# A change to a kernel

A Trainium2 kernel in raw Bass. Each change is traced through the code before it is run; then its result is given, and at the end why.

## The inputs

From the reference program:

~~~python
kernel_name = 'mk_hybrid_d2_jaxref_r8_54c0f6'
~~~

The reference program's inputs, by name, type and shape:

~~~text
L0_attn_a_x: float32 [4, 1024, 128]
L0_attn_a_Wqkv: float32 [128, 384]
L0_attn_a_bqkv: float32 [384]
L0_attn_a_Wo: float32 [128, 128]
L0_attn_a_bo: float32 [128]
L0_attn_b_Wqkv: float32 [128, 384]
L0_attn_b_bqkv: float32 [384]
L0_attn_b_r_sigma: float32 []
L0_attn_b_Wproj: float32 [128, 128]
L0_attn_b_bproj: float32 [128]
L0_ffn_W: float32 [8, 128, 128]
L0_ffn_b: float32 [8, 128]
L0_ffn_logits: float32 [8]
L0_ffn_u: float32 [8]
L1_attn_a_Wq: float32 [128, 128]
L1_attn_a_Wk: float32 [128, 128]
L1_attn_a_Wv: float32 [128, 128]
L1_attn_a_u: float32 [16, 8]
L1_attn_a_v: float32 [16, 8]
L1_attn_a_Wo: float32 [128, 128]
L1_attn_a_bo: float32 [128]
L1_attn_b_Wq: float32 [128, 128]
L1_attn_b_bq: float32 [128]
L1_attn_b_Wk: float32 [128, 128]
L1_attn_b_bk: float32 [128]
L1_attn_b_Wv: float32 [128, 128]
L1_attn_b_bv: float32 [128]
L1_attn_b_Wo: float32 [128, 128]
L1_attn_b_bo: float32 [128]
L1_ffn_weight: float32 [128, 128]
L1_ffn_disha: float32 [64, 128]
~~~

## The kernel

This version passes the check below. Parts that the changes do not touch are left out, as marked.

~~~python
from contextlib import ExitStack
from dataclasses import dataclass
import numpy as np
import concourse.bass as bass
from concourse import mybir
F32 = mybir.dt.float32
BF16 = mybir.dt.bfloat16
ALU = mybir.AluOpType
ACT = mybir.ActivationFunctionType
AX = mybir.AxisListType
B, T, C, H, D = 4, 1024, 128, 16, 8
P = 128
NT = T // P
HALF = 512
SLOTS = 4
STAGES = 4
MASKED, RBF, REL, ROPE = range(STAGES)
HEADS = B * H
# ... lines 19 to 24 left out
BASE = 6 * D
ROW = P // 2
VCOLS = D + 1
HCOLS = NT * VCOLS
# ... lines 29 to 48 left out
TURN_SLOT = [3, 0, 6, 5]
# ... lines 50 to 60 left out
class Round:
# ... lines 62 to 72 left out
    def turned(self):
        return self.maxes + min(self.turn + 1, len(self.qk))
def rounds():
    out, tick, exps, maxes, narrow = {}, 0, 0, 0, 0
    for n in range(-2, LAST):
        s = max(n, 0) // HEADS
        ahead = QK_UNITS[stage(n + 2)] if soft(n + 2) else []
        wide = s == RBF and not ahead
        kq = [] if n < 0 else NARROW_RBF if s == RBF and ahead else KQ_UNITS[s]
        turn = TURN_SLOT[stage(n + 1)] if soft(n + 1) else -1
        slots = max(len(kq), len(ahead))
# ... lines 84 to 89 left out
ROUNDS = rounds()
# ... lines 91 to 122 left out
INTERVALS = LAST // H
# ... lines 124 to 132 left out
def on_vector(j):
    return 0 <= j < INTERVALS and j // B == RBF
def normalised_by_scalar(j):
# ... lines 136 to 141 stand in the diff
    def later(self, tick, us):
        return tick + max(1, int(np.ceil(us / self.us)))
    def pool(self, name, tick, us):
        need = max(1, int(np.ceil(us / self.us)))
        while True:
            n = max(m for m in range(H * self.j, LAST) if ROUNDS[m].tick <= tick)
            rd, u = ROUNDS[n], tick - ROUNDS[n].tick
            first, end = (0, rd.slots) if rd.wide else (3, 8) if rd.s == MASKED else (4, rd.slots - 2)
# ... lines 150 to 152 left out
        self.taken.update(range(tick, tick + need))
        self.at[name] = tick
        return tick + need
# ... lines 156 to 161 stand in the diff
        return tick + 1
    def norm(self, j, i, w, tick, steps):
        if centred_by_pool(j):
            for k, us in enumerate((2.9, 2.8, 2.2, 2.9, 1.9)):
# ... lines 166 to 170 left out
        for t in range(NT):
            self.at["xn" + w, j, i, t] = tick + t * self.tiles
        return [tick + t * self.tiles + 2 for t in (3, 7)]
    def lay(self, j):
        at, i = self.at, j + 1
# ... lines 176 to 181 left out
        if i < INTERVALS:
            turned = self.norm(j, i, "a", base + 1, 1)
# ... lines 184 to 196 left out
        for f in late:
# ... lines 198 to 201 left out
            turned = self.norm(j, f, "f", end + 1, 1)
# ... lines 203 to 209 left out
        at = self.at
# ... lines 211 to 217 left out
        at, s = self.at, i // B
# ... lines 219 to 224 left out
        tick = ready
# ... lines 226 to 236 left out
        i, at = j + 1, self.at
# ... lines 238 to 259 left out
def plan():
# ... lines 261 to 264 left out
    p.idle(INTERVALS, ROUNDS[LAST - 1].tick + ROUNDS[LAST - 1].slots)
    return p
PLAN = plan()
AT, FILL = PLAN.at, PLAN.fill
def records_to(i):
    return 16 * sum(STORES[k // B] for k in range(i + 1))
def swaps_to(i):
# ... lines 272 to 277 stand in the diff
        self.due = next(pieces, None)
    def go(self, tick):
        while self.due is not None and self.due <= tick:
            self.due = next(self.pieces, None)
def build(nc, a, k, out):
# ... lines 283 to 286 left out
    heads_out = nc.dram_tensor("heads_out", [HEADS, P, 2 * P], F32, kind="Internal").ap()
    inverses = nc.dram_tensor("inverses", [2 * HALF // P // 2 * H, 2 * P], F32, kind="Internal").ap()
    ctx = ExitStack()
    with ctx:
        def sb(name, shape, dt=F32):
            return ctx.enter_context(nc.sbuf_tensor(name, shape, dt))
        def ps(name, shape):
            return ctx.enter_context(nc.psum_tensor(name, shape, F32))
# ... lines 295 to 301 left out
        values = sb("values", [P, 2, H * HCOLS + 24])
        after = sb("after", [P, SLOTS, HCOLS])
# ... lines 304 to 308 left out
        xn = sb("xn", [P, NT, C])
        xnT = sb("xnT", [P, T])
        proj = sb("proj", [P, 4, T])
# ... lines 312 to 314 left out
        norms = spare[:, 0:4 * HALF].bitcast(F32).rearrange("p (a t) -> p a t", a=2)
# ... lines 316 to 328 left out
        mparts = sb("mparts", [P, 2, 3, NT], BF16)
        mrow = sb("mrow", [3 * NT, P], BF16)
        zsc = sb("zsc", [P, B, NT, H])
# ... lines 332 to 336 left out
        heads_of = sb("heads_of", [P, H])
# ... lines 338 to 345 left out
        cols = sb("cols", [P, 16])
# ... lines 347 to 349 left out
        minus_sigma = sb("minus_sigma", [P, 2 * H])
# ... lines 351 to 353 left out
        hide_qk = sb("hide_qk", [P, 2, P], BF16)
        hide_kq = sb("hide_kq", [P, 2, P], BF16)
        low_seen = sb("low_seen", [P, 8 * P], BF16)
# ... lines 357 to 365 stand in the diff
        s_c1 = sem("s_c1")
        s_set = sem("s_set")
# ... lines 368 to 373 left out
        s_exp = sem("s_exp")
# ... lines 375 to 377 left out
        s_sm = sem("s_sm")
# ... lines 379 to 385 left out
        s_pf = sem("s_pf")
        s_pc = sem("s_pc")
        ln = {w: {n: sem(f"s_{w}_{n}") for n in ("stat", "aggr", "eps", "rstd", "xn")} for w in "fa"}
# ... lines 389 to 421 left out
        def bank_kq(rd, u):
            if rd.wide:
                y = 2 * (((rd.n - HEADS) * NT + u) % 3)
                return ring[:, y:y + 2]
            return ring[:, 3 + (rd.narrow + u) % 3]
        def probs_of(n, u):
            rd = ROUNDS[n]
            if rd.wide:
                y = 2 * (((n - HEADS) * NT + u) % 4)
                return probs[:, y:y + 2].rearrange("p a q -> p (a q)")
            return probs[:, (rd.narrow + u) % NBUF]
        def view(n):
            return values[:, (n // H) % 2, 0:H * HCOLS].rearrange("p (h t e) -> p t h e", t=NT, e=VCOLS)
        PROJECTED = {0: [[(0, 1)], [(1, 0)]], 1: [[(0, 2)], [(2, 3)]], 2: [[(1, 4), (2, 5)], [(0, None)]],
                     3: [[(1, 7)], [(0, 8)]]}
# ... lines 437 to 444 stand in the diff
            j = interval_of(f)
            if j + 1 < INTERVALS and f + 2 == j:
# ... lines 447 to 456 left out
        def soft_before(f):
            return sum(g // B != RBF for g in range(f))
        @block.sync
        def _(sp):
# ... lines 461 to 483 left out
            def load(n):
# ... lines 485 to 506 left out
                if s == REL:
                    j, h = n // H, n % H
                    sp.wait_ge(s_pc, FILL["fill", j - 1, j, "va", 1] + 1)
# ... lines 510 to 658 left out
            for rd in ROUNDS.values():
                for u in range(rd.slots):
                    if u == 0 and rd.n >= 0:
                        if rd.n:
                            sp.wait_ge(s_st, rd.exps)
# ... lines 664 to 685 left out
        def _(pe):
            def unit_kq(rd, u):
                n, s, slot = rd.n, rd.s, rd.n % SLOTS
                keys, qs = rowset(s)
                unit, e = rd.kq[u], rd.exps + u
                if u == 0:
# ... lines 692 to 694 left out
                        pe.wait_ge(s_ldm[slot], places_to(n))
                    if n % HEADS == 0:
                        pe.wait_ge(s_kc[s], 16 * SLOTS * (4, 1, 2, 1)[(RBF, MASKED, REL, ROPE).index(s)])
# ... lines 698 to 705 stand in the diff
                if rd.wide:
                    (kt, _, _, _), = unit
                    for h in range(2):
                        rows = slice(h * ROW, h * ROW + BASE + 6)
                        mm = pe.matmul(bank[:, h], keys[rows, slot, kt * P:(kt + 1) * P], qs[rows, slot, h * HALF:(h + 1) * HALF],
                                       start=True, stop=True)
                elif s == REL:
                    rows = slice(0, ROW + BASE + 3)
                    if upper(unit):
                        for i, (kt, qt, _, at) in enumerate(unit):
                            mm = pe.matmul(bank[:, at * P:(at + 1) * P], keys[rows, slot, kt * P:(kt + 1) * P],
                                           qst_up[rows, slot, qt * P:(qt + 1) * P], start=i == 0, stop=i == len(unit) - 1)
                    else:
# ... lines 719 to 722 left out
                        for qq, p0, p1 in ((qst_up, lo, cut), (qs, cut, hi)):
                            if p1 > p0:
                                mm = pe.matmul(bank[:, p0 - lo:p1 - lo], keys[rows, slot, kt * P:(kt + 1) * P],
                                               qq[rows, slot, p0:p1], start=p0 == lo, stop=p1 == hi and m1 <= m0)
                        if m1 > m0:
                            mm = pe.matmul(bank[:, m0 - lo:m1 - lo], identb[:, :], low_kq[:, m0 - first:m1 - first],
                                           start=False, stop=True)
                else:
                    rows = slice(ROW, ROW + BASE + (6 if s == RBF else 3))
                    half = slice(ROW, P)
                    for i, (kt, q0, nt, at) in enumerate(unit):
                        hidden = s == MASKED and q0 <= kt < q0 + nt
                        end = i == len(unit) - 1
                        mm = pe.matmul(bank[:, at * P:(at + nt) * P], keys[rows, slot, kt * P:(kt + 1) * P],
                                       qs[rows, slot, q0 * P:(q0 + nt) * P], start=i == 0, stop=end and not hidden)
                        if hidden:
                            c = (at + kt - q0) * P
                            for h in range(2):
                                mm = pe.matmul(bank[:, c:c + P], halves[half, h], hide_kq[half, h], start=False,
                                               stop=end and h == 1)
                mm.then_inc(s_st, 1)
            def unit_qk(rd, u):
# ... lines 745 to 747 left out
                unit = rd.qk[u]
                item = rd.maxes + u + (0 <= rd.turn < u)
                if u == 0:
# ... lines 751 to 763 stand in the diff
                        for i, (qt, kt, _, at) in enumerate(unit):
                            mm = pe.matmul(bank[:, at * P:(at + 1) * P], qst_up[rows, slot, qt * P:(qt + 1) * P],
                                           keys[rows, slot, kt * P:(kt + 1) * P], start=i == 0, stop=i == len(unit) - 1)
                    else:
# ... lines 768 to 770 left out
                        for qq, p0, p1 in ((qs, lo, cut), (qst_up, cut, hi)):
                            if p1 > p0:
                                mm = pe.matmul(bank[:, p0 - lo:p1 - lo], qq[rows, slot, qt * P:(qt + 1) * P],
                                               keys[rows, slot, p0:p1], start=p0 == lo, stop=p1 == hi)
                else:
                    rows, half = slice(0, BASE), slice(0, ROW)
                    for i, (qt, k0, nt, at) in enumerate(unit):
                        hidden = s == MASKED and k0 <= qt < k0 + nt
                        end = i == len(unit) - 1
                        mm = pe.matmul(bank[:, at * P:(at + nt) * P], qs[rows, slot, qt * P:(qt + 1) * P],
                                       keys[rows, slot, k0 * P:(k0 + nt) * P], start=i == 0, stop=end and not hidden)
                        if hidden:
                            c = (at + qt - k0) * P
                            for h in range(2):
                                mm = pe.matmul(bank[:, c:c + P], halves[half, h], hide_qk[half, h], start=False,
                                               stop=end and h == 1)
                mm.then_inc(s_s, 1)
            def unit_both(rd, u):
                n, m = rd.n, rd.n + 2
                e, item = rd.exps + u, rd.maxes + u + (0 <= rd.turn < u)
                (keys, qs), (keys_m, qs_m) = rowset(stage(n)), rowset(stage(m))
                if u == 0:
                    pe.wait_ge(s_ldm[n % SLOTS], places_to(n))
                    pe.wait_ge(s_ld[m % SLOTS], loads_to(m))
# ... lines 795 to 801 stand in the diff
                        end, hidden = i == len(rd.kq[u]) - 1, q0 <= kt < q0 + nt
                        c = (at + kt - q0) * P
                        mm = pe.matmul(scores[:, at * P:(at + nt) * P], keys[ROW:ROW + BASE + 3, n % SLOTS, kt * P:(kt + 1) * P],
# ... lines 805 to 812 stand in the diff
                        cm = (to + qt - k0) * P
                        mm = pe.matmul(tops[:, to * P:(to + mt) * P], qs_m[0:BASE, m % SLOTS, qt * P:(qt + 1) * P],
                                       keys_m[0:BASE, m % SLOTS, k0 * P:(k0 + mt) * P], start=i == 0, stop=end_m and not hidden_m)
                        if end_m and not hidden_m:
                            mm.then_inc(s_s, 1)
                    for h in range(2):
                        if i < len(rd.kq[u]) and hidden:
                            mm = pe.matmul(scores[:, c:c + P], halves[high, h], hide_kq[high, h], start=False, stop=end and h == 1)
                            if end and h == 1:
                                mm.then_inc(s_st, 1)
                        if i < len(rd.qk[u]) and hidden_m:
                            mm = pe.matmul(tops[:, cm:cm + P], halves[low, h], hide_qk[low, h], start=False, stop=end_m and h == 1)
                            if end_m and h == 1:
                                mm.then_inc(s_s, 1)
# ... lines 827 to 835 stand in the diff
                e, h = rd.exps + u, n % H
                pe.wait_ge(s_exp, e + 1)
                if u == 0:
                    if n:
                        pe.wait_ge(s_ev, n)
                    if h == 0:
                        j = n // H
                        pe.wait_ge(s_pc, FILL["fill", j - 1, j, "va", 1] + 1)
                src, final = probs_of(n, u), u == len(rd.kq) - 1
                if rd.s == REL and upper(rd.kq[u]):
                    pe.wait_ge(s_up, 2 * (n - REL * HEADS) + (2 if final else 1))
                if final and rd.s == REL:
                    pe.wait_ge(s_zv, n - REL * HEADS + 1)
# ... lines 849 to 853 left out
                for kt, qt, at in tiles:
# ... lines 855 to 859 left out
                    mm = pe.matmul(ppv[32 * g:32 * g + 32, c:c + P], values[:, (n // H) % 2, v:v + 32],
                                   src[:, at * P:(at + 1) * P], start=u == 0 and qt < 4, stop=last,
                                   tile_position=(0, 32 * g))
                mm.then_inc(s_pv, 1)
            def filled(name):
                if name[1] == INTERVALS and name[3] == "ff":
                    pe.wait_ge(s_pc, FILL[*name[:3], "tf", 1] + 1)
                elif name[1] == INTERVALS and name[3] == "wo":
# ... lines 868 to 873 stand in the diff
                    pe.wait_ge(s_pc, FILL["fill", -1, 0, "ta", name[4] % 2] + 1)
            def turn_norm(j, i, w, count, t):
                for h in range(2):
                    yield AT["fill", j, i, t, h]
                    filled(("fill", j, i, t, h))
                    bank = bank_of(("fill", j, i, t, h))
                    pe.wait_ge(ln[w]["xn"], NT * count + 4 * h + 4)
                    for n in range(4):
                        mm = pe.transpose(bank[:, n * P:(n + 1) * P], xn[:, 4 * h + n], ident[:, :])
                    mm.then_inc(s_pf, 1)
            def starts():
                for j in range(-1, INTERVALS - 1):
# ... lines 886 to 889 left out
                    for n, w in enumerate(ws):
                        for h in range(2):
                            name = ("fill", j, i, "pr", 2 * n + h)
                            yield AT[name]
                            filled(name)
                            pe.matmul(bank_of(name)[:, :], w, xnT[:, h * HALF:(h + 1) * HALF], start=True, stop=True).then_inc(s_pf, 1)
                    for h in range(2):
                        name = ("fill", j, i, "va", h)
                        yield AT[name]
                        filled(name)
                        bank = bank_of(name)
                        for t in range(4):
                            mm = pe.matmul(bank[:, t * P:(t + 1) * P], xnT[:, (4 * h + t) * P:(4 * h + t + 1) * P], wv[:, s],
                                           start=True, stop=True)
                        mm.then_inc(s_pf, 1)
                    if s == RBF:
                        name = ("fill", j, i, "nm", 0)
                        yield AT[name]
                        filled(name)
# ... lines 909 to 915 stand in the diff
                    if s == REL:
                        name = ("fill", j, i, "zs", 0)
                        yield AT[name]
# ... lines 919 to 925 stand in the diff
                for f in range(INTERVALS):
                    s, j = f // B, interval_of(f)
                    if j == INTERVALS:
                        yield AT["recip", j, f]
                        pe.wait_ge(s_rc, soft_before(f) + 1)
                        for g in range(4):
                            mm = pe.matmul(ring[:, 4 + g // 2, g % 2 * 2 * P:(g % 2 + 1) * 2 * P], spread[:, g], dens[:, :],
                                           start=True, stop=True)
                        mm.then_inc(s_bd, 1)
                    for h in range(2):
# ... lines 936 to 944 left out
                        for t in range(4):
                            g, c = seat(s, 4 * h + t)
                            q = 2 * P * g + c
                            mm = pe.matmul(bank_of(name)[:, t * P:(t + 1) * P], oT[:, q:q + P], wo[:, s], start=True, stop=True)
                        mm.then_inc(s_pf, 1)
                    yield from turn_norm(j, f, "f", f, "tf")
                    for h in range(2):
# ... lines 952 to 955 left out
                        for t in range(4):
                            mm = pe.matmul(bank_of(name)[:, t * P:(t + 1) * P], xnT[:, (4 * h + t) * P:(4 * h + t + 1) * P], wf[:, s // 2],
                                           start=True, stop=True)
                        mm.then_inc(s_pf, 1)
# ... lines 960 to 991 left out
        def _(act):
            def take_out(n):
# ... lines 994 to 996 left out
                if n == REL * HEADS:
                    act.wait_ge(s_ev, n)
                nc.scalar.activation(osb[:, n % SLOTS], ppv[:, 0:2 * P], ACT.Copy).then_inc(s_ev, 1)
            def exponential(rd, u):
                e = rd.exps + u
                act.wait_ge(s_st, e + 1)
                back = 3 if rd.wide or rd.s == RBF and ROUNDS[rd.n - 1].wide and u < NBUF else NBUF - 1
                if e > back:
                    act.wait_ge(s_pv, e - back)
                src = bank_kq(rd, u)
                if rd.wide:
                    src = src.rearrange("p a q -> p (a q)")
                nc.scalar.activation(probs_of(rd.n, u), src, ACT.Exp, scale=1.0 if rd.s == RBF else SCALE).then_inc(s_exp, 1)
            def normalise(j, i, w, b, earlier):
                for t in range(NT):
                    yield AT["xn" + w, j, i, t]
                    if t == 0:
                        act.wait_ge(ln[w]["rstd"], i + 1)
                        act.wait_ge(s_pf, FILL[earlier] + 1)
                    if centred_by_pool(j):
                        nc.scalar.activation(xn[:, t], xn[:, t], ACT.Identity, scale=rstd[:, 1, t:t + 1]).then_inc(ln[w]["xn"], 1)
                        continue
                    nc.scalar.activation(xn[:, t], x[:, b, t], ACT.Identity, scale=rstd[:, 1, t:t + 1], bias=shift[:, 1, t:t + 1])\
                        .then_inc(ln[w]["xn"], 1)
            def turned_norm(j, i, t):
                for h in range(2):
                    yield AT["take", j, i, t, h]
                    act.wait_ge(s_pf, FILL["fill", j, i, t, h] + 1)
                    nc.scalar.activation(xnT[:, h * HALF:(h + 1) * HALF], bank_of(("fill", j, i, t, h))[:, :], ACT.Copy).then_inc(s_pc, 1)
            def starts():
                for j in range(-1, INTERVALS - 1):
                    i = j + 1
                    s = i // B
                    if on_vector(j):
                        continue
                    if normalised_by_scalar(j):
                        yield from normalise(j, i, "a", i % B, xn_before_start(i))
                    yield from turned_norm(j, i, "ta")
                    for n, targets in enumerate(PROJECTED[s]):
                        for h in range(2):
                            yield AT["take", j, i, "pr", 2 * n + h]
# ... lines 1038 to 1045 left out
                            act.wait_ge(s_pf, FILL["fill", j, i, "pr", 2 * n + h] + 1)
                            bank = bank_of(("fill", j, i, "pr", 2 * n + h))
                            for slot, col in targets:
                                o = proj[:, slot, h * HALF:(h + 1) * HALF] if i else parts[:, n, 0, h * HALF:(h + 1) * HALF]
                                if col is None:
                                    ins = nc.scalar.activation(o, bank[:, :], ACT.Copy)
                                else:
                                    ins = nc.scalar.activation(o, bank[:, :], ACT.Identity, bias=cols[:, col:col + 1])
                            ins.then_inc(s_pc, 1)
                    if i == 0:
                        for n in range(2):
                            act.wait_ge(s_q0, 2 * n + 2)
                            nc.scalar.activation(parts[:, n, 1], work[:, n], ACT.Copy).then_inc(s_a0, 1)
                        act.wait_ge(s_q0, 6)
                        for e in range(6):
                            act.dma_start(records_q[0:EARLY, e * D:(e + 1) * D], parts[0:EARLY * D, 1, QPARTS6[e]]).then_inc(s_r0, 16)
# ... lines 1062 to 1074 stand in the diff
                    if on_vector(j):
                        continue
                    if j == INTERVALS:
# ... lines 1078 to 1080 left out
                        act.wait_ge(s_pf, FILL["fill", interval_of(f - 1), f - 1, "wo", 1] + 1)
# ... lines 1082 to 1084 left out
                    if normalised_by_scalar(j):
# ... lines 1086 to 1088 left out
            nc.scalar.activation(warm[:, :], half_pow[:, 0:1], ACT.Copy)
            act.wait_ge(s_x[0], 16)
            for dst, src in [(t[:, 1], a["L0_attn_b_Wqkv"][:, n * C:(n + 1) * C]) for n, t in enumerate((wq, wk, wv))] + \
# ... lines 1092 to 1112 left out
            for rd in ROUNDS.values():
                if rd.n == REL_WORK:
                    act.wait_ge(s_c2, NC2[0])
                for u in range(rd.slots):
# ... lines 1117 to 1120 left out
                    if u == rd.slots // 2 and soft(rd.n + 1) and stage(rd.n + 1) == REL:
                        m = rd.n + 1 - REL * HEADS
# ... lines 1123 to 1130 left out
        @block.vector
        def _(dve):
            def maxima(rd, u):
# ... lines 1134 to 1140 stand in the diff
                    for qt, _, _, at in unit:
                        to = 2 * NT + qt
                        ins = dve.tensor_tensor_reduce(seen[:, item % 3, at * P:(at + 1) * P], bank[:, at * P:(at + 1) * P], up_seen[:, :],
                                                       1.0, 3.0 * BIG, ALU.add, ALU.max, mx[:, slot, to:to + 1])
                    ins.then_inc(s_sm, 1)
                elif len(unit) == 2 and unit[0][2] == unit[1][2]:
                    to, end = unit[0][0], NT + unit[1][0]
                    dve.tensor_reduce(mx[:, slot, to:end + 1:end - to], bank[:, :].rearrange("p (t q) -> p t q", t=2), AX.X, ALU.max)\
                        .then_inc(s_sm, 1)
                elif stage(n) == REL and -4 < unit[0][1] - unit[0][0] < 2:
                    (qt, k0, _, _), = unit
                    first = (3 + k0 - qt) * P
                    dve.wait_ge(s_sm, item - 2)
                    dve.tensor_tensor_reduce(seen[:, item % 3], bank[:, :], low_seen[:, first:first + HALF], 1.0, 3.0 * BIG, ALU.add, ALU.max,
                                             mx[:, slot, (k0 >= 4) * NT + qt:(k0 >= 4) * NT + qt + 1]).then_inc(s_sm, 1)
                else:
                    for qt, k0, nt, at in unit:
                        to = (k0 >= 4) * NT + qt
                        ins = dve.tensor_reduce(mx[:, slot, to:to + 1], bank[:, at * P:(at + nt) * P], AX.X, ALU.max)
                    ins.then_inc(s_sm, 1)
            def take_out(n):
                dve.wait_ge(s_pv, exps_to(n))
                dve.wait_ge(s_os[n % SLOTS], 16 * (n // SLOTS))
                if n == RBF * HEADS:
                    dve.wait_ge(s_ev, n)
                dve.tensor_copy(osb[:, n % SLOTS], ppv[:, 0:2 * P]).then_inc(s_ev, 1)
            def row_max(rd):
                n = rd.n + 2
                columns = COLUMNS[stage(n)]
                dve.wait_ge(s_sm, rd.maxes + len(rd.qk) + (rd.turn >= 0))
                if stage(n) == REL:
                    dve.wait_ge(s_zc, n - REL * HEADS + 1)
                dve.tensor_reduce(mall[:, n % HEADS // H, n % H], mx[:, n % SLOTS, 0:columns * NT].rearrange("p (a t) -> p t a", a=columns),
                                  AX.X, ALU.max).then_inc(s_mf, 1)
            def copy_max(rd):
                m = rd.n + 1
                dve.wait_ge(s_s, rd.turned() + 1)
# ... lines 1178 to 1184 stand in the diff
                    yield AT[*name, t]
                    if t == 0 and w == "a" and count:
                        dve.wait_ge(ln["f"]["xn"], NT * max(0, count - 3))
                    if t == 0 and w == "f":
                        dve.wait_ge(ln["a"]["xn"], NT * min(INTERVALS, interval_of(count) + 2))
# ... lines 1190 to 1194 left out
            def normalise(j, i, w, b, earlier):
                for t in range(NT):
                    yield AT["xn" + w, j, i, t]
                    if t == 0:
                        dve.wait_ge(ln[w]["rstd"], i + 1)
                        if earlier is not None:
                            dve.wait_ge(s_pf, FILL[earlier] + 1)
                    dve.tensor_scalar(xn[:, t], x[:, b, t], meanvar[:, t, 0:1], rstd[:, 1, t:t + 1], ALU.subtract, ALU.mult)\
                        .then_inc(ln[w]["xn"], 1)
            def turned_norm(j, i, t):
# ... lines 1205 to 1211 stand in the diff
                        yield AT["take", j, i, "pr", 2 * n + h]
                        if n == 0 and h == 0:
# ... lines 1214 to 1225 stand in the diff
                    i = j + 1
                    s, b = i // B, i % B
                    if not centred_by_pool(j):
# ... lines 1229 to 1234 left out
                    if not normalised_by_scalar(j):
# ... lines 1236 to 1241 left out
                    if s == RBF:
                        yield AT["square", j, i]
                        dve.wait_ge(s_pc, FILL["fill", j, i, "pr", 3] + 1)
                        dve.tensor_tensor(work[:, 0], proj[:, 0], proj[:, 0], ALU.mult).then_inc(s_sq, 1)
                        dve.tensor_tensor(work[:, 1], proj[:, 2], proj[:, 2], ALU.mult).then_inc(s_sq, 1)
                    if s == REL and on_vector(j):
                        for h in range(2):
# ... lines 1249 to 1255 stand in the diff
                        for n, ((slot, col),) in enumerate(PROJECTED[s]):
                            for h in range(2):
                                name, half = ("fill", j, i, "pr", 2 * n + h), slice(h * HALF, (h + 1) * HALF)
                                dve.wait_ge(s_pc, FILL[name] + 1)
                                dve.scalar_tensor_tensor(out=work[:, n, half], in0=bank_of(name)[:, :], scalar=cols[:, col:col + 1],
                                                         in1=parts[:, n, 0, half], op0=ALU.add, op1=ALU.subtract).then_inc(s_q0, 1)
# ... lines 1262 to 1266 left out
                    if s != REL:
                        for h in range(2):
                            yield AT["take", j, i, "va", h]
                            dve.wait_ge(s_pf, FILL["fill", j, i, "va", h] + 1)
                            dve.tensor_tensor(view(H * i)[:, 4 * h:4 * h + 4, :, 0:D],
                                              bank_of(("fill", j, i, "va", h))[:, :].rearrange("p (t h d) -> p t h d", t=4, h=H),
                                              bv[:, s].rearrange("p (h d) -> p h d", h=H).unsqueeze(1).to_broadcast([P, 4, H, D]),
                                              ALU.add).then_inc(s_pc, 1)
# ... lines 1275 to 1285 stand in the diff
                    s, b, j = f // B, f % B, interval_of(f)
                    xb = x[:, b]
                    if s != RBF:
# ... lines 1289 to 1291 left out
                    if j == INTERVALS:
                        dve.wait_ge(s_bd, 1)
                        dve.wait_ge(s_ot, 64 * (f + 1))
                        for g in range(2):
                            q = slice(g * HALF, (g + 1) * HALF)
                            dve.tensor_tensor(oT[:, q], ring[:, 4 + g], oT[:, q], ALU.mult).then_inc(s_od, 1)
                    for h in range(2):
                        name = ("fill", j, f, "wo", h)
                        yield AT["take", *name[1:]]
                        dve.wait_ge(s_xb, f + 1)
                        dve.wait_ge(s_pf, FILL[name] + 1)
                        dve.tensor_tensor(xb[:, 4 * h:4 * h + 4], bank_of(name)[:, :].rearrange("p (t c) -> p t c", t=4),
                                          xb[:, 4 * h:4 * h + 4], ALU.add).then_inc(s_pc, 1)
                        if j == INTERVALS:
                            dve.wait_ge(s_pc, FILL[name] + 1)
                            yield from statistics(("statf", j, f), "f", f, b, 4 * h, 4 * h + 4 + h)
                    if j < INTERVALS and not centred_by_pool(j):
                        yield AT["statf", j, f, 0]
                        dve.wait_ge(s_pc, FILL["fill", j, f, "wo", 1] + 1)
# ... lines 1311 to 1315 left out
                    for h in range(2):
# ... lines 1317 to 1319 left out
                        dve.wait_ge(s_pf, FILL["fill", j, f, "ff", h] + 1)
                        dve.tensor_tensor(xb[:, 4 * h:4 * h + 4], bank_of(("fill", j, f, "ff", h))[:, :].rearrange("p (t c) -> p t c", t=4),
                                          xb[:, 4 * h:4 * h + 4], ALU.add).then_inc(s_pc, 1)
                    dve.wait_ge(s_pc, FILL["fill", j, f, "ff", 1] + 1)
                    dve.sem_inc(s_fx, 2)
            def choose():
# ... lines 1326 to 1328 left out
                dve.tensor_tensor(wf[:, 1], wf[:, 1], wadd[:, :], ALU.add).then_inc(s_wf, 1)
                dve.tensor_scalar(sig2[:, 1:2], sig2[:, 0:1], 2.0, None, ALU.mult).then_inc(s_pick, 1)
                dve.wait_ge(s_pick, 11)
                dve.tensor_scalar(minus_sigma[:, :], neghalf[:, :], sig2[:, 1:2], None, ALU.mult).then_inc(s_pick, 1)
                dve.tensor_scalar(wf[:, 0], wcand[:, 0], pick[:, 11, 0:1], None, ALU.mult).then_inc(s_pick, 1)
                dve.tensor_scalar(bff[:, :], bcand[:, 0], pick[:, 11, 0:1], None, ALU.mult).then_inc(s_pick, 1)
                for e in range(1, NOPS):
                    yield ROUNDS[H + 1].tick + 2 * e
                    dve.wait_ge(s_pick, 12 + 2 * e)
                    for dst, src in ((wf[:, 0], wcand[:, e]), (bff[:, :], bcand[:, e])):
                        ins = dve.scalar_tensor_tensor(out=dst, in0=src, scalar=pick[:, 11, e:e + 1], in1=dst, op0=ALU.mult,
                                                       op1=ALU.add).then_inc(s_pick, 1)
# ... lines 1341 to 1350 left out
            dve.tensor_reduce(pick[:, 7, 0:1], pick[:, 6], AX.X, ALU.add).then_inc(s_pick, 1)
# ... lines 1352 to 1382 left out
        def _(pool):
# ... lines 1384 to 1474 left out
            def starts():
                for j in range(-1, INTERVALS - 1):
# ... lines 1477 to 1513 left out
                    K, Q, X, Y = (proj[:, e] for e in range(4))
# ... lines 1515 to 1637 left out
    wide = np.arange(P + 1)
# ... lines 1639 to 1681 left out
~~~

## The check

Each version is built for the chip and then run in the instruction-level simulator with its race detector on. The run must end, and the outputs must be finite and agree with the reference within bounds. A version can fail by a data race, a semaphore race, a deadlock, NaN or inf, wrong values, a read of memory that it has not written, or a refusal by the build. The simulator fills memory that was never written with NaN and refuses most reads of bytes that still belong to an earlier tile. The race detector takes semaphore waits and drains, with what follows from them, as order. Queue order serves between TensorE's matmuls and transposes, except in the row-tile case below; on another engine it does not order a compute instruction's write after an earlier compute instruction's read, whatever the distance. It also counts as data races, when nothing orders them, two engines on one PSUM bank and 32-partition quadrant, reads included; two matmuls from different row tiles of one tiling mode into one bank and quadrant; and two Pool instructions in which different Q7 cores both read or both write the same 16 partitions, the cores being counted from each operand's start partition. A wait on an engine's compute instruction covers its earlier compute instructions. Most reads of SBUF or PSUM bytes last written under another tensor's name are refused, padding included.

## Change 1, to the kernel above

~~~diff
--- before.py
+++ after.py
@@ -136,6 +136,7 @@
     return 0 <= j < INTERVALS and j // B in (MASKED, ROPE)
 def centred_by_pool(j):
     return ROPE * B <= j < INTERVALS
+WIDE_ENDS = ROUNDS[HEADS].tick, ROUNDS[2 * HEADS - 2].tick
 class Plan:
     def __init__(self):
         self.at, self.fill = {}, {}
@@ -156,6 +157,7 @@
     def bank(self, name, tick):
         self.fill[("fill", *name)] = len(self.fill)
         tick = max(tick, self.free)
+        tick += tick + 1 in WIDE_ENDS
         self.at[("fill", *name)] = tick
         self.at[("take", *name)] = tick + 1
         self.free = tick + self.apart
@@ -272,6 +274,23 @@
     return 16 * sum(SWAPS[k // B] for k in range(i + 1))
 def pool_ops_to(i):
     return sum(POOL_OPS[k // B] for k in range(1, i))
+def turns():
+    due = {AT[name]: name for name in FILL if 0 <= name[1] < INTERVALS}
+    order = []
+    for rd in ROUNDS.values():
+        for u in range(rd.slots):
+            if u < len(rd.qk):
+                order.append(rd.maxes + u + (0 <= rd.turn < u))
+            if u == rd.turn:
+                order.append(rd.turned())
+            if not rd.wide and rd.tick + u in due:
+                order.append(due[rd.tick + u])
+    return order
+TURNS = turns()
+PLACE_OF = {who: at for at, who in enumerate(TURNS)}
+SHARED = (0, 1, 2, 6)
+def fills_to(tick):
+    return sum(AT[name] < tick for name in FILL)
 class Steps:
     def __init__(self, pieces):
         self.pieces = pieces
@@ -357,9 +376,8 @@
         seen = sb("seen", [P, 3, HALF])
         low_kq = sb("low_kq", [P, P + 1], BF16)
         up_seen = sb("up_seen", [P, P], BF16)
-        ring = ps("ring", [P, 6, HALF])
+        ring = ps("ring", [P, 7, HALF])
         ppv = ps("ppv", [P, HALF])
-        pm = ps("pm", [P, HALF])
         s_x = [sem(f"s_x{i}") for i in range(B)]
         s_c0 = sem("s_c0")
         s_ck = sem("s_ck")
@@ -437,8 +455,18 @@
         def bank_of(name):
             if name[1] == INTERVALS:
                 return ring[:, {"wo": 0, "tf": 2, "ff": 0}[name[3]] + name[4]]
-            k = FILL[name] % 7
-            return pm if name[1] >= 0 or k == 0 else ring[:, k - 1]
+            if name[1] < 0:
+                return ring[:, (FILL[name] - 1) % 7]
+            return shared(name) if name in PLACE_OF else ring[:, 6]
+        def shared(who):
+            return ring[:, SHARED[PLACE_OF[who] % len(SHARED)]]
+        def left(who):
+            at = PLACE_OF[who] - len(SHARED)
+            if at < 0:
+                return s_pc, FILL["fill", -1, 0, "va", 1] + 1
+            if TURNS[at] in FILL:
+                return s_pc, FILL[TURNS[at]] + 1
+            return s_sm, TURNS[at] + 1
         def xn_before_start(i):
             return ("fill", i - 2, i - 4, "tf", 1) if i >= 4 else ("fill", i - 2, i - 1, "ta", 1)
         def xn_before_finish(f):
@@ -698,8 +726,10 @@
                 if rd.wide and n == RBF * HEADS and u < 3:
                     pe.wait_ge(s_sm, rd.maxes)
                     pe.wait_ge(s_exp, rd.exps)
+                    pe.wait_ge(s_pc, fills_to(rd.tick))
                 elif s == RBF and not rd.wide and ROUNDS[n - 1].wide and u < 3:
                     pe.wait_ge(s_exp, rd.exps)
+                    pe.wait_ge(s_pc, fills_to(rd.tick))
                 elif e >= 3:
                     pe.wait_ge(s_exp, e - 2)
                 bank = bank_kq(rd, u)
@@ -751,13 +781,8 @@
                     pe.wait_ge(s_ld[slot], loads_to(n))
                     if n % HEADS == 0:
                         pe.wait_ge(s_kc[s], 16 * SLOTS * (4, 1, 2, 1)[(RBF, MASKED, REL, ROPE).index(s)])
-                if item >= 3:
-                    pe.wait_ge(s_sm, item - 2)
-                else:
-                    pe.wait_ge(s_pc, FILL["fill", -1, 0, "va", 1] + 1)
-                if rd.s == RBF and ROUNDS[rd.n - 1].wide and u < 3:
-                    pe.wait_ge(s_exp, rd.exps)
-                bank = ring[:, item % 3]
+                pe.wait_ge(*left(item))
+                bank = shared(item)
                 if s == REL:
                     rows = slice(0, ROW + BASE)
                     if upper(unit):
@@ -795,7 +820,7 @@
                 if e >= 3:
                     pe.wait_ge(s_exp, e - 2)
                 low, high = slice(0, ROW), slice(ROW, P)
-                scores, tops = bank_kq(rd, u), ring[:, item % 3]
+                scores, tops = bank_kq(rd, u), shared(item)
                 for i in range(max(len(rd.kq[u]), len(rd.qk[u]))):
                     if i < len(rd.kq[u]):
                         kt, q0, nt, at = rd.kq[u][i]
@@ -805,8 +830,8 @@
                                        qs[ROW:ROW + BASE + 3, n % SLOTS, q0 * P:(q0 + nt) * P], start=i == 0, stop=end and not hidden)
                         if end and not hidden:
                             mm.then_inc(s_st, 1)
-                    if i == 0 and item >= 3:
-                        pe.wait_ge(s_sm, item - 2)
+                    if i == 0:
+                        pe.wait_ge(*left(item))
                     if i < len(rd.qk[u]):
                         qt, k0, mt, to = rd.qk[u][i]
                         end_m, hidden_m = i == len(rd.qk[u]) - 1, k0 <= qt < k0 + mt
@@ -827,9 +852,8 @@
             def turn_max(rd):
                 pe.wait_ge(s_mp, 4 * (soft_index(rd.n + 1) + 1))
                 item = rd.turned()
-                if item >= 3:
-                    pe.wait_ge(s_sm, item - 2)
-                pe.transpose(ring[:, item % 3].bitcast(BF16)[0:3 * NT, 0:P], mparts[:, (rd.n + 1) % 2].rearrange("p a t -> p (a t)"),
+                pe.wait_ge(*left(item))
+                pe.transpose(shared(item).bitcast(BF16)[0:3 * NT, 0:P], mparts[:, (rd.n + 1) % 2].rearrange("p a t -> p (a t)"),
                              identb[:, :]).then_inc(s_s, 1)
             def take_values(n, u):
                 rd = ROUNDS[n]
@@ -868,6 +892,8 @@
                     pe.wait_ge(s_pc, FILL[*name[:4], 0])
                 elif 0 <= name[1] < INTERVALS:
                     pe.wait_ge(s_pc, FILL[name])
+                    if name in PLACE_OF:
+                        pe.wait_ge(*left(name))
                 elif name[1] < 0 and name[2:] == (0, "va", 1):
                     pe.wait_ge(s_pc, FILL["fill", -1, 0, "ta", 0] + 1)
                 elif name[1] < 0 and name[3] != "ta":
@@ -909,7 +935,7 @@
                         for g in range(4):
                             if g % 2 == 0:
                                 pe.wait_ge(s_sq, 2 * (i - RBF * B) + g // 2 + 1)
-                            mm = pe.matmul(pm[32 * g:32 * g + 32, :], minus_sigma[:, :],
+                            mm = pe.matmul(bank_of(name)[32 * g:32 * g + 32, :], minus_sigma[:, :],
                                            work[:, g // 2, g % 2 * HALF:(g % 2 + 1) * HALF],
                                            start=True, stop=True, tile_position=(0, 32 * g))
                         mm.then_inc(s_pf, 1)
@@ -919,7 +945,7 @@
                         filled(name)
                         pe.wait_ge(s_pl, pool_ops_to(i) + 9)
                         for t in range(NT):
-                            mm = pe.matmul(pm[:, t * H:(t + 1) * H], proj[:, 1, t * P:(t + 1) * P], heads_of[:, :],
+                            mm = pe.matmul(bank_of(name)[:, t * H:(t + 1) * H], proj[:, 1, t * P:(t + 1) * P], heads_of[:, :],
                                            start=True, stop=True)
                         mm.then_inc(s_pf, 1)
             def finishes():
@@ -1062,13 +1088,13 @@
                     if s == RBF:
                         yield AT["take", j, i, "nm", 0]
                         act.wait_ge(s_pf, FILL["fill", j, i, "nm", 0] + 1)
-                        nc.scalar.activation(norms[:, 0], pm[:, :], ACT.Copy).then_inc(s_pc, 1)
+                        nc.scalar.activation(norms[:, 0], bank_of(("fill", j, i, "nm", 0))[:, :], ACT.Copy).then_inc(s_pc, 1)
                     if s == REL:
                         for h in range(2):
                             yield AT["take", j, i, "va", h]
                             act.wait_ge(s_pf, FILL["fill", j, i, "va", h] + 1)
                             nc.scalar.activation(view(H * i)[:, 4 * h:4 * h + 4, :, 0:D],
-                                                 pm[:, :].rearrange("p (t h d) -> p t h d", t=4, h=H), ACT.Copy).then_inc(s_pc, 1)
+                                                 bank_of(("fill", j, i, "va", h))[:, :].rearrange("p (t h d) -> p t h d", t=4, h=H), ACT.Copy).then_inc(s_pc, 1)
             def finishes():
                 for f in range(INTERVALS):
                     j = interval_of(f)
@@ -1134,7 +1160,7 @@
                 n = rd.n + 2
                 slot, unit = n % SLOTS, rd.qk[u]
                 item = rd.maxes + u + (0 <= rd.turn < u)
-                bank = ring[:, item % 3]
+                bank = shared(item)
                 dve.wait_ge(s_s, item + 1)
                 if stage(n) == REL and upper(unit):
                     dve.wait_ge(s_sm, item - 2)
@@ -1178,7 +1204,7 @@
                 if soft_index(m) > 0:
                     prev = m - 1 if soft(m - 1) else RBF * HEADS - 1
                     dve.wait_ge(s_ldm[prev % SLOTS], places_to(prev))
-                dve.tensor_copy(mrow[:, :], ring[:, rd.turned() % 3].bitcast(BF16)[0:3 * NT, 0:P]).then_inc(s_sm, 1)
+                dve.tensor_copy(mrow[:, :], shared(rd.turned()).bitcast(BF16)[0:3 * NT, 0:P]).then_inc(s_sm, 1)
             def statistics(name, w, count, b, first=0, end=NT + 1):
                 done = sum(not centred_by_pool(interval_of(f)) for f in range(count)) if w == "f" else count
                 for t in range(first, end):
@@ -1205,7 +1231,7 @@
                 for h in range(2):
                     yield AT["take", j, i, t, h]
                     dve.wait_ge(s_pf, FILL["fill", j, i, t, h] + 1)
-                    dve.tensor_copy(xnT[:, h * HALF:(h + 1) * HALF], pm[:, :]).then_inc(s_pc, 1)
+                    dve.tensor_copy(xnT[:, h * HALF:(h + 1) * HALF], bank_of(("fill", j, i, t, h))[:, :]).then_inc(s_pc, 1)
             def project(j, i, s):
                 for n, targets in enumerate(PROJECTED[s]):
                     for h in range(2):
@@ -1214,12 +1240,13 @@
                             dve.wait_ge(s_pl, pool_ops_to(i))
                             dve.wait_ge(s_rec, records_to(i - 1))
                         dve.wait_ge(s_pf, FILL["fill", j, i, "pr", 2 * n + h] + 1)
+                        bank = bank_of(("fill", j, i, "pr", 2 * n + h))
                         for slot, col in targets:
                             o = proj[:, slot, h * HALF:(h + 1) * HALF]
                             if col is None:
-                                ins = dve.tensor_copy(o, pm[:, :])
+                                ins = dve.tensor_copy(o, bank[:, :])
                             else:
-                                ins = dve.tensor_scalar(o, pm[:, :], cols[:, col:col + 1], None, ALU.add)
+                                ins = dve.tensor_scalar(o, bank[:, :], cols[:, col:col + 1], None, ALU.add)
                         ins.then_inc(s_pc, 1)
             def starts():
                 for j in range(-1, INTERVALS - 1):
@@ -1249,7 +1276,7 @@
                             yield AT["take", j, i, "va", h]
                             dve.wait_ge(s_pf, FILL["fill", j, i, "va", h] + 1)
                             dve.tensor_copy(view(H * i)[:, 4 * h:4 * h + 4, :, 0:D],
-                                            pm[:, :].rearrange("p (t h d) -> p t h d", t=4, h=H)).then_inc(s_pc, 1)
+                                            bank_of(("fill", j, i, "va", h))[:, :].rearrange("p (t h d) -> p t h d", t=4, h=H)).then_inc(s_pc, 1)
                     if i == 0:
                         dve.wait_ge(s_dset, 2)
                         dve.wait_ge(s_c0, NC0[0])
@@ -1275,11 +1302,11 @@
                     if s == RBF and on_vector(j):
                         yield AT["take", j, i, "nm", 0]
                         dve.wait_ge(s_pf, FILL["fill", j, i, "nm", 0] + 1)
-                        dve.tensor_copy(norms[:, 0], pm[:, :]).then_inc(s_pc, 1)
+                        dve.tensor_copy(norms[:, 0], bank_of(("fill", j, i, "nm", 0))[:, :]).then_inc(s_pc, 1)
                     if s == REL:
                         yield AT["take", j, i, "zs", 0]
                         dve.wait_ge(s_pf, FILL["fill", j, i, "zs", 0] + 1)
-                        dve.tensor_tensor(zsc[:, b], pm[:, 0:NT * H].rearrange("p (t h) -> p t h", t=NT),
+                        dve.tensor_tensor(zsc[:, b], bank_of(("fill", j, i, "zs", 0))[:, 0:NT * H].rearrange("p (t h) -> p t h", t=NT),
                                           zmask[:, :].unsqueeze(2).to_broadcast([P, NT, H]), ALU.add).then_inc(s_pc, 1)
             def finishes():
                 for f in range(INTERVALS):
~~~

### Trace

1. The hunks, in order.
- `WIDE_ENDS` is added, and `Plan.bank` moves a fill one tick when `tick + 1` is the first tick of round 64 or round 126.
- `turns()`, `TURNS`, `PLACE_OF`, `SHARED = (0, 1, 2, 6)` and `fills_to` are added.
- PSUM: `ring` goes from 6 to 7 banks and `pm` goes away.
- `bank_of`, `shared` and `left` pick a bank and the semaphore that frees it.
- `unit_kq` gains two `s_pc` waits. `unit_qk`, `unit_both` and `turn_max` swap `s_sm` waits for `left(item)`, and `filled` gains `left(name)`.
- Matmuls and takes that named `pm` (`nm`, `zs`, `va`, `pr`, norm turns) now use `bank_of`. `maxima` and `copy_max` use `shared`.

2. Space. Before: 6 + 1 + 1 = 8 banks of 2 KiB. After: 7 + 1 = 8, or 16 KiB per partition. The Trainium skill's PSUM page gives 8 banks, so it fits exactly. Each matmul output stays inside one bank.

3. Is the rotation consistent between engines? `TURNS` takes, per slot, the score item `rd.maxes + u + (0 <= rd.turn < u)`, then the turn item, then the fill. Take a turn of 3 with more than four qk units: u=0..3 give maxes+0..3, the turn gives maxes+4, and u=4 gives maxes+5. Round 62 has no `ahead`, so `turned()` is maxes+0. Each id matches the one that PE and DVE compute. Writer and reader both call `shared` on the same id, so both use the same bank.

4. Is a bank free when place k writes it? Place k-4 is the preceding rotating user of that bank. If it was a score or turn item, `left` gives `s_sm, TURNS[at] + 1`, which DVE raises on the reading instruction. If it was a fill, it gives `s_pc, FILL[TURNS[at]] + 1`, raised by the take. Places 0 to 3 wait for `FILL["fill", -1, 0, "va", 1] + 1`, hence for every opening fill. Example: places item 0, fill, item 1, fill, item 2: item 2 reuses bank 0 and waits `s_sm >= 1`, even though `item - 2` would have been 0. The rotation closes.

5. Could the `s_pc` wait be met by a different increment, since ACT and DVE both raise it? `filled` keeps `pe.wait_ge(s_pc, FILL[name])` for every middle fill, and each take waits for its own `s_pf` count. Take k+1 therefore follows take k through PE, and the increments are one ordered chain. `s_sm` increments come in DVE item order. No semaphore race shows.

6. Opening fills. `(FILL - 1) % 7` gives fill 0 bank 6, fills 1 to 6 banks 0 to 5, and fill 7 bank 6. That is the former layout with `pm` renamed ring bank 6. Fill 7 waits for the take of `ta` 0, which frees bank 6.

7. Entry to the wide rounds. A wide unit uses pairs (0,1), (2,3), (4,5). Fills of rounds 62 and 63 may sit in banks 0 to 2. Round 64, u=0,1,2, waits `s_sm >= rd.maxes`, `s_exp >= rd.exps` and now `s_pc >= fills_to(rd.tick)`. All three kinds of earlier reader are covered. Later wide units reuse pairs under `s_exp >= e - 2`.

8. Bank 6 during wide rounds. Fills there are absent from `PLACE_OF`, so they use `ring[:, 6]` and serialise through `s_pc >= FILL[name]`. Could the last MASKED score item still be read there? The round-64 unit has waited `s_sm >= rd.maxes` earlier on the PE queue. This needs the kq unit to precede a fill in the same slot; the PE slot loop is left out.

9. Exit. Round 126 is narrow RBF with REL ahead. The removed lines in `unit_qk` waited `s_exp >= rd.exps`; is anything left for banks 0 to 2? `unit_kq` at u<3 keeps `pe.wait_ge(s_exp, rd.exps)` and adds `s_pc >= fills_to(rd.tick)`, so a qk unit issued after it inherits both, including the drain of bank 6. Again the order inside the slot is in left-out lines; `unit_both` and the names' order put kq first. From the printed lines there is no opposite order.

10. Do the new waits hang? A fill at tick t is taken at t+1. At the boundaries, a fill at T-1 would be taken at T, while PE at T waits for it. `tick += tick + 1 in WIDE_ENDS` pushes it to T, which `fills_to(T)` excludes by its strict `<`. Takes of counted fills are due by T-1. `self.free` and the return value use the moved tick, so fills stay in increasing order.

11. Do the rotating waits hang? The tightest slot run is fill at t, then qk, turn and fill at t+1, then qk at t+2: the fourth place after the fill waits at t+2 for a take due at t+1. A take depends on its fill and earlier work, none of it at t+2. A score item at t, with fills in every slot and no turn, is reused at t+2, after DVE's maxima of t. No cycle appears. `due` would drop a fill only if two shared a tick, and `self.free = tick + self.apart` separates them for any `apart` of at least one; its definition is left out.

12. Row tiles and interleaving. In `unit_both`, low-row matmuls go to banks {0,1,2,6} and high-row ones to 3 to 5, so never one bank. The `left` wait stands before the first write to `tops`. Fills with full rows enter a shared bank only after its reader finished. `nm` writes four column tiles in four quadrants of one bank, which the PSUM page of the Trainium skill allows.

13. Accumulation bits. Each score group starts with `start=i == 0`, `p0 == lo` or, in the wide rounds, `start=True`, clearing its bank, and no two groups are open in one bank. Fill chunks each use `start=True` with no later accumulation. Interleaved groups in `unit_both` use different banks.

14. The tail. `wo` of the last interval writes banks 0 and 1, where middle fills may now have been. The line before the middle branch, `pe.wait_ge(s_pc, FILL[*name[:4], 0])`, sits under the `"wo"` branch and waits for all earlier fills. `tf` in banks 2 and 3 follows on PE. `recip` keeps banks 4 and 5, which no shared item touches.

15. Weighing. No certain fault appears. The riskiest access is the first REL qk write into banks 0 to 2 and 6 after the wide rounds, without its own `s_exp` wait. It is closed by `pe.wait_ge(s_exp, rd.exps)` and `pe.wait_ge(s_pc, fills_to(rd.tick))` in `unit_kq`, given kq first in the slot. The forecast is a pass, with a small remainder for a data race there or a stall.

Verdict before the run: it passes the check (chance of passing: 82 in 100).

### Result

The version deadlocked.

~~~text
DeadlockException: Deadlock detected!
simulate(): machine quiescent with 51 timeline(s) still parked — deadlock:
  core 0 I-2780: parked on SemWait { wait: SyncWait { sync_type: semaphore, id: 128, ant_name: Some("s_st"), wait_mode: sem_ge_imm, wait_value: Some(2304), wait_reg: None }, receive_overhead_ns: 0 }
  core 0 I-32824: parked on SemWait { wait: SyncWait { sync_type: semaphore, id: 142, ant_name: Some("s_pc"), wait_mode: sem_ge_imm, wait_value: Some(173), wait_reg: None }, receive_overhead_ns: 29 }
  core 0 I-50076: parked on SemWait { wait: SyncWait { sync_type: semaphore, id: 128, ant_name: Some("s_st"), wait_mode: sem_ge_imm, wait_value: Some(2302), wait_reg: None }, receive_overhead_ns: 4 }
[cut]
~~~

## Trying a fix

The message, cut after three waits, has `s_st` at 2304, `s_pc` at 173 and `s_st` at 2302; likely SP's `rd.exps`, PE's `left`, and ACT's `exponential`. Step 11 trusts each take at its fill's tick plus one. But ACT's `starts` runs all of `normalise` before `turned_norm`: the take of "ta" 0 follows xn tile 7, though `norm` places its fill two ticks after tile 3. With `tiles` above one, four `TURNS` places pass first. PE then waits in `left` for that take, and ACT, short of tile 7, for PE's next scores. `pe.wait_ge(*left(item))` set it off. The repair tried here makes the planned take true. `Plan.bank` serves "ta" and "tf" on both engines, while ACT's order for "tf" is partly left out.

~~~diff
--- before.py
+++ after.py
@@ -158,4 +158,6 @@
         self.fill[("fill", *name)] = len(self.fill)
         tick = max(tick, self.free)
+        if 0 <= name[0] < INTERVALS and name[2] in ("ta", "tf"):
+            tick = max(tick, self.at["xn" + name[2][1], name[0], name[1], NT - 1] - 1)
         tick += tick + 1 in WIDE_ENDS
         self.at[("fill", *name)] = tick
~~~

The take of the first half then falls no earlier than tile 7, so the generator reaches it at its planned tick and `left` waits only for work already due. Bank count and semaphore totals stay. The second half was planned at tile 7 plus two, so it moves only if `apart` exceeds three. The risks are a left-out line of the plan that depends on the old tick, and a second late take in the last intervals. Chance of passing: 77 in 100.

The patched version passed the check.

The pass bears out that a late take of the first half closed the cycle; the patched version was not run on a chip. The patch moves the "ta" and "tf" fills together, so the pass alone does not tell which of the two PE waited for. `tiles` stands in left-out lines, so "With `tiles` above one" was not confirmed by itself. The patch cures the fault by moving fills, without a new wait. It gives up transposing the first half two ticks after tile 3, also in REL intervals, where ACT takes but does not normalise. Taking between tiles in ACT's `normalise` might keep the earlier fill.

## Why change 1 failed

The rule comes from the code: `Steps.go` advances only while `self.due <= tick`, and one generator issues its steps in program order, so a planned tick is the earliest moment of a take, not its moment.

In the passing kernel such fills lay in `pm`: the next fill waited for the take, and the score writes to the ring did not. A chip would hang too (not run): the Trainium skill's hang page names unsatisfiable semaphore waits as a cause.

The trace in hindsight. Step 11 went wrong: "A take depends on its fill and earlier work, none of it at t+2." It took the planned tick `AT["take", ...]` as the moment ACT issues the take. The printed `yield from normalise(...)` before `yield from turned_norm(j, i, "ta")`, read beside the `(3, 7)` that `norm` returns, would have shown work of later ticks ahead of the take.

Step 10 rests on the same assumption with "Takes of counted fills are due by T-1": due is not issued. Step 4 named the right semaphore for bank reuse, and step 5 the chain of takes, but neither asked when ACT reaches a take. Step 15's "No certain fault appears" and its small remainder for a stall follow from step 11. The patched version makes step 11's assumption hold for these takes by planning the fill later.

To carry over. When a change makes one engine wait for a step of another, such as score matmuls for the take of a fill, check where the other engine's program really issues that step, not its planned tick; work issued ahead of it that itself needs what the waiting engine issues behind its wait closes a cycle.
